# A change to a kernel

A Trainium2 kernel in raw Bass. Each change is traced through the code before it is run; then its result is given, and at the end why.

## The inputs

The reference program's inputs, by name, type and shape:

~~~text
x: float32 [32, 64, 256]
ctx_2048: float32 [32, 64, 256]
L0_ffn_gate_w: float32 [8, 256]
L0_ffn_gate_bias: float32 [8]
L0_ffn_shared_gw: float32 [704, 256]
L0_ffn_shared_dw: float32 [256, 352]
L0_ffn_up_w: float32 [8, 352, 256]
L0_ffn_down_w: float32 [8, 256, 176]
~~~

## The kernel

This version passes the check below. Parts that the changes do not touch are left out, as marked.

~~~python
import concourse.bass as bass
from concourse import mybir
from contextlib import ExitStack
def xattn_moe_kernel(nc, x, ctx_kv, ctx_kvT, up_wT, down_wT, shared_upT, shared_dnT, gate_wT, gate_bias, out):
    F32, F32R, BF16 = mybir.dt.float32, mybir.dt.float32r, mybir.dt.bfloat16
    U32, I32 = mybir.dt.uint32, mybir.dt.int32
    ALU, ACT, AX = mybir.AluOpType, mybir.ActivationFunctionType, mybir.AxisListType
    P = 128
    TOK, D = x.shape
    S = 64
    B2 = P // S
    NT = TOK // P
    DC = D // P
    E = up_wT.shape[1]
    K = 2
    H = up_wT.shape[2] // (2 * DC)
    HS = shared_upT.shape[2] // 2
    SC = -(-HS // P)
# ... lines 19 to 23 left out
    assert P < H <= P + HP
# ... lines 25 to 29 left out
    GT = 2
    GN = GT * P
    NG = NT // GT
    BATCHES = [(0, 4), (4, 8), (8, 12), (12, 16)]
    NL = 4
    slot_rows = nc.dram_tensor("slot_rows", [E * REG + PADT * P, ROW], F32, kind="Internal").ap()
    expert_out = nc.dram_tensor("expert_out", [TRASH + PADT * P, D], F32, kind="Internal").ap()
    with ExitStack() as stack:
        def sb(name, shape, dt=F32):
            return stack.enter_context(nc.sbuf_tensor(name, shape, dt))
# ... lines 40 to 43 left out
        def sem(name):
            return stack.enter_context(nc.semaphore(name))
        bank = [stack.enter_context(nc.psum_tensor(f"bank{i}", [P, 512], F32)) for i in range(8)]
        x_all = sb("x_all", [P, NT, D])
# ... lines 48 to 52 left out
        uph = sb("uph", [P, E, DC * 2 * H], F32R)
        upl, up_raw = shared_place("upl", [P, E, DC * 2 * H])
        dnh = sb("dnh", [P, E, DC * D], F32R)
        dnl, dn_raw = shared_place("dnl", [P, E, DC * D])
# ... lines 57 to 63 left out
        cr = sb("cr", [P, NL, D])
        crT = sb("crT", [P, NL, DC, B2, S])
# ... lines 66 to 70 left out
        att = sb("att", [P, 2, B2 * DC * D])
        vT = sb("vT", [P, 2, DC, B2, S])
        stats = sb("stats", [P, 2, 6])
        stats2 = sb("stats2", [P, 2, 6])
        mv = sb("mv", [P, 2, 2, 2])
# ... lines 76 to 81 stand in the diff
        ri = sb("ri", [P, 2, DC * B2])
        ident = sb("ident", [P, P])
        below = sb("below", [P, P], BF16)
        ones = sb("ones", [P, P], BF16)
        mhalf = sb("mhalf", [P, 2])
# ... lines 87 to 98 left out
        both = sb("both", [P, NT, E], BF16)
# ... lines 100 to 104 left out
        first = sb("first", [P, E])
# ... lines 106 to 121 left out
        vT_flat = vT[:, :, :, :, :].rearrange("p j c b s -> p (j c b s)")
# ... lines 123 to 126 left out
        fidx = z_all[:, :, D + 1:D + 1 + K]
        att_flat = att[:, :, :].rearrange("p j c -> p (j c)")
        cr_flat = cr[:, :, :].rearrange("p j d -> p (j d)")
        xs = [cr_flat[:, i * ROW:(i + 1) * ROW] for i in range(3)]
        ys = [att_flat[:, 3 * ROW + i * D:3 * ROW + (i + 1) * D] for i in range(3)]
# ... lines 132 to 139 stand in the diff
        s_dn = [bank[3][:, 0:D], bank[4][:, 0:D]]
        e_xt = [bank[6][:, 0:D], bank[3][:, 0:D]]
        late_gu = [bank[3], bank[6], bank[1]]
        late_dn = [bank[0][:, 0:D], bank[4][:, 0:D]]
        e_gu = [bank[0], bank[1]]
        e_ht = [bank[5][:, 0:D], bank[4][:, 0:D]]
        e_y = [bank[7][:, 0:D], bank[2][:, 0:D]]
        x_in = [sem(f"x_in{i}") for i in range(5)]
# ... lines 148 to 159 stand in the diff
        z_done = sem("z_done")
        zt_done, zh_done, zl_done = sem("zt_done"), sem("zh_done"), sem("zl_done")
        lg_done, el_done = sem("lg_done"), sem("el_done")
        gw_done, sw_high, sw_low = sem("gw_done"), sem("sw_high"), sem("sw_low")
        up_high, up_low, dn_high, dn_low = sem("up_high"), sem("up_low"), sem("dn_high"), sem("dn_low")
        hi_late, ew_last = sem("hi_late"), sem("ew_last")
        both_done, rank_done = sem("both_done"), sem("rank_done")
        dest_done, tab_done, sent = sem("dest_done"), sem("tab_done"), sem("sent")
        count_done, pads_out = sem("count_done"), sem("pads_out")
        sup_done, ssg_done, shm_done = sem("sup_done"), sem("ssg_done"), sem("shm_done")
        sdn_done, sacc_done = sem("sdn_done"), sem("sacc_done")
        xs_in = [sem(f"xs_in{i}") for i in range(3)]
        yi_done = sem("yi_done")
        ext_done, exh_done, exl_done = sem("ext_done"), sem("exh_done"), sem("exl_done")
        eup_done, esg_done, ehm_done = sem("eup_done"), sem("esg_done"), sem("ehm_done")
        eht_done, ehh_done, ehl_done = sem("eht_done"), sem("ehh_done"), sem("ehl_done")
        edn_done, ey_done = sem("edn_done"), sem("ey_done")
        y_out = [sem(f"y_out{i}") for i in range(3)]
        YG = [(0, 2), (2, 4), (4, 8), (8, 12), (12, 16)]
        yk_in = [sem(f"yk_in{i}") for i in range(len(YG))]
        w_done, y0_done, y1_done, fin_done = sem("w_done"), sem("y0_done"), sem("y1_done"), sem("fin_done")
        hm_pad = sem("hm_pad")
        stored = sem("stored")
        c_dve = sem("c_dve")
        c_pool = sem("c_pool")
        block = stack.enter_context(nc.Block())
        STEPS = range(-3, NT + 3)
        def live(t):
            return 0 <= t < NT
        WARM = 10
        FILL = 4
# ... lines 191 to 193 left out
        def batch(p, part):
            of = [r for r in range(len(BATCHES)) if BATCHES[r][1] - 1 + 4 + part == p]
            return of[0] if of else None
        def sending():
            at = []
            for a, b in BATCHES:
                for t in range(a, b):
                    at.append(max(b + 6, at[-1] + 1 if at else 0))
            return {t: p for t, p in enumerate(at) if p <= NT}
        SEND_STEP = sending()
# ... lines 204 to 217 stand in the diff
            return yk_in[[i for i, (a, b) in enumerate(YG) if a <= t < b][0]], 16
        TAILS = 2
        def tails_after(n):
# ... lines 221 to 233 stand in the diff
        @block.sync
        def _(sp):
            xv = x.rearrange("(t p) d -> t p d", p=P)
            cv = ctx_kv.rearrange("(t p) d -> t p d", p=P)
            tv = ctx_kvT
            def load_x(i):
                a, b = XG[i]
                sp.dma_start(x_all[:, a:b, :], xv[a:b].rearrange("t p d -> p t d")).then_inc(x_in[i], 16)
            def load_rows(p):
                if p >= NL:
                    sp.wait_ge(sc_done, B2 * (p - NL + 1))
                sp.dma_start(cr[:, p % NL, :], cv[p]).then_inc(c_in[p % NL], 16)
            def load_columns(p):
# ... lines 247 to 256 stand in the diff
            load_rows(1)
            load_columns(0)
            load_x(2)
            load_rows(2)
            load_columns(1)
            load_rows(3)
            load_columns(2)
            load_columns(3)
            sp.dma_start(gws[:], gate_wT).then_inc(g_in, 16)
            sp.dma_start(bias[:], gate_bias).then_inc(g_in, 16)
            load_x(3)
            sp.dma_start(su_raw[:, :, :], shared_upT).then_inc(sw_in, 16)
# ... lines 269 to 279 stand in the diff
                    sp.dma_start(rows[:, :, 0:D], no_token[:, :].unsqueeze(1).broadcast_to([P, PADT, D])).then_inc(pads_in, 16)
                    sp.dma_start(rows[:, :, D:ROW], no_place[:, :, :]).then_inc(pads_in, 16)
            def pad_experts():
                sp.wait_ge(pad_row, 5)
                sp.wait_ge(count_done, 1)
                for e in range(E):
                    at = sp.value_load(padrow[0:1, e:e + 1], min_val=0, max_val=E * REG - P)
                    sp.dma_start(slot_rows[bass.ds(at, P), :], pad_tile[:, :]).then_inc(pads_out, 16)
            pad_experts()
            sp.wait_ge(sc_done, B2 * NT)
            sp.wait_ge(sent, 16 * K * NT)
            sp.wait_ge(pads_in, 32)
            sp.wait_ge(pads_out, 16 * E)
            sp.wait_ge(tab_done, 2)
            for t in range(SLOTS):
                if t >= 3:
                    sp.wait_ge(ext_done, t - 2)
                    sp.wait_ge(yi_done, t - 2)
                at = sp.value_load(srow[0:1, t:t + 1], min_val=0, max_val=E * REG + (SPARE - 1) * P)
                sp.dma_start(xs[t % 3], slot_rows[bass.ds(at, P), :]).then_inc(xs_in[t % 3], 16)
            for i in range(3):
                sp.wait_ge(y_out[i], 16 * len(range(i, SLOTS, 3)))
            yv = expert_out[0:TRASH, :].rearrange("(p t k) d -> p t (k d)", t=NT, k=K)
            for i, (a, b) in enumerate(YG):
                sp.dma_start(y_all[:, a:b, :], yv[:, a:b, :]).then_inc(yk_in[i], 16)
            ov = out.rearrange("(t p) d -> t p d", p=P)
            for t in range(NT):
                sp.wait_ge(fin_done, t + 1)
                sp.dma_start(ov[t], x_all[:, t, :]).then_inc(stored, 16)
            sp.wait_ge(stored, 16 * NT)
        @block.gpsimd
        def _(pool):
            def iota(ap, pattern, base, mult):
                return nc.gpsimd.iota(ap, pattern, base=base, channel_multiplier=mult,
                                      allow_small_or_imprecise_dtypes=True)
            nc.gpsimd.memset(mhalf[:], -0.5)
            nc.gpsimd.memset(vscale[:, 0:1], 1.0).then_inc(vs_done, 1)
            nc.gpsimd.memset(vscale[:, 1:2], SCALE ** -2).then_inc(vs_done, 1)
            nc.gpsimd.memset(ident[:], 0.0).then_inc(c_pool, 1)
            pool.wait_ge(c_pool, 1)
            nc.gpsimd.affine_select(out=ident[:], in_=ident[:], compare_op=ALU.not_equal, fill=1.0,
                                    base=0, pattern=[[-1, P]], channel_multiplier=1).then_inc(id_done, 1)
            n_pool = [1]
            def prepare():
                nc.gpsimd.memset(no_token[:], 0.0).then_inc(pad_row, 1)
                nc.gpsimd.memset(no_place[:, :, :], -1.0).then_inc(c_pool, 1)
                n_pool[0] += 1
                pool.wait_ge(c_pool, n_pool[0])
# ... lines 328 to 334 left out
                nc.gpsimd.memset(below[:], 1.0).then_inc(c_pool, 1)
                nc.gpsimd.memset(lower[:], 1.0).then_inc(c_pool, 1)
                n_pool[0] += 2
                pool.wait_ge(c_pool, n_pool[0])
# ... lines 339 to 342 left out
            def make_pad():
                nc.gpsimd.memset(pad_tile[:, 0:D], 0.0).then_inc(c_pool, 1)
                nc.gpsimd.memset(pad_tile[:, D + 1:ROW], -1.0).then_inc(c_pool, 1)
                n_pool[0] += 2
                pool.wait_ge(c_pool, n_pool[0])
                iota(pad_tile[:, D:D + 1], [[0, 1]], TRASH + SPARE * P, 1).then_inc(pad_row, 2)
            def z_tails():
                nc.gpsimd.memset(z_all[:, :, D:ROW], 0.0).then_inc(c_pool, 1)
                n_pool[0] += 1
                pool.wait_ge(c_pool, n_pool[0])
                iota(z_all[:, :, D], [[K, NT]], 0, K * NT).then_inc(ztail_done, 1)
            def gate_split():
                pool.wait_ge(g_in, 32)
                nc.gpsimd.tensor_copy(gwh[:], gws[:]).then_inc(c_pool, 1)
                n_pool[0] += 1
                pool.wait_ge(c_pool, n_pool[0])
# ... lines 359 to 363 left out
            def scatter(t):
                for r, (a, b) in enumerate(BATCHES):
                    if t == a:
                        pool.wait_ge(dest_done, r + 1)
                pool.wait_ge(z_done, t + 1)
# ... lines 369 to 372 left out
            def deviations(p):
                j = p % 2
                n0, n1 = int(not live(p - 1)), 1 + int(live(p + 3))
                if live(p - 3):
                    pool.wait_ge(z_done, p - 2)
# ... lines 378 to 384 stand in the diff
                if k >= 2:
                    pool.wait_ge(out_done, k - 1)
                pool.wait_ge(sum_done, k + 1)
                nc.gpsimd.tensor_tensor(vT[:, j, :, :, :].rearrange("p c b s -> p (c b) s"),
                                        crT[:, k % NL, :, :, :].rearrange("p c b s -> p (c b) s"),
                                        ri[:, j, :].unsqueeze(2).broadcast_to([P, DC * B2, S]),
                                        ALU.mult).then_inc(vt_done, 1)
            def expert_low(e):
                pool.wait_ge(up_high, e + 1)
                nc.gpsimd.tensor_tensor(upl[:, e, :], up_raw[:, e, :], uph[:, e, :].bitcast(F32),
                                        ALU.subtract).then_inc(up_low, 1)
            for p in STEPS:
                if live(p):
# ... lines 398 to 407 stand in the diff
                if p == -2:
                    gate_split()
                if 1 <= p < DC + 1:
                    shared_low(p - 1)
                if p == -1:
# ... lines 413 to 423 left out
            for t in range(NT):
                pool.wait_ge(y1_done, t + 1)
                pool.wait_ge(y0_done, t + 1)
                nc.gpsimd.tensor_tensor(x_all[:, t, :], x_all[:, t, :], y_all[:, t, D:2 * D],
                                        ALU.add).then_inc(fin_done, 1)
        @block.scalar
        def _(act):
            def copy(o, i):
                return nc.scalar.activation(o, i, ACT.Copy)
            def shared_piece(n):
                if n < NG * SC:
                    m = CHUNK[n % SC]
                    act.wait_ge(sup_done, n + 1)
                    if n >= 2:
                        act.wait_ge(shm_done, n - 1)
                    if n in EARLY:
                        nc.scalar.activation(s_sg[0:m, n % 2, :], gu(n)[0:m, 0:GN], ACT.Tanh,
                                             scale=0.5).then_inc(ssg_done, 1)
# ... lines 442 to 454 stand in the diff
                j = k % 2
                if k >= 2:
                    act.wait_ge(out_done, k - 1)
                act.wait_ge(nb_done, B2 * k + b + 1)
                for c in range(DC):
                    n = c * B2 + b
                    m = (b * DC + c) * D
                    last = nc.scalar.activation(att[:, j, m:m + D], ps_s[j][b][:, c * D:(c + 1) * D],
                                                ACT.Exp, bias=nb[:, j, n:n + 1],
                                                accum_out=rs[:, j, n:n + 1])
                last.then_inc(exp_done, 1)
            def normalised(p):
                j = p % 2
                act.wait_ge(nm_done, p + 4)
                if live(p + 3):
                    k = p + 3
                    if k >= 2:
                        act.wait_ge(sc_done, B2 * (k - 1))
                    nc.scalar.activation(q[:, k % 2, :], x_all[:, k, :], ACT.Identity, bias=nm[:, j, 1:2],
                                         scale=rstd[:, j, 1:2]).then_inc(q_done, 1)
                if live(p - 1):
# ... lines 476 to 478 left out
                    nc.scalar.activation(z_all[:, k, 0:D], x_all[:, k, :], ACT.Identity, bias=nm[:, j, 0:1],
                                         scale=rstd[:, j, 0:1]).then_inc(z_done, 1)
            def from_z_bank(p):
                if live(p - 3):
                    act.wait_ge(zt_done, p - 2)
                if live(p - 4):
                    act.wait_ge(lg_done, p - 3)
                    nc.scalar.activation(el[:, p - 4, :], logits, ACT.Exp, scale=-1.0).then_inc(el_done, 1)
                if live(p - 3):
                    k = p - 3
                    copy(zTh[:, :, k * P:(k + 1) * P], zT.rearrange("p (c t) -> p c t", c=DC)).then_inc(zh_done, 1)
            for p in STEPS:
                if live(p):
# ... lines 492 to 495 left out
                if live(p + 2) or live(p - 2):
# ... lines 497 to 499 left out
                if up_split(p) is not None:
                    expert_high(up_split(p), False)
                if down_split(p) is not None:
                    expert_high(down_split(p), True)
                if after(p) is not None:
                    shared_piece(after(p))
            for s in ESTEPS:
                if s == LATE_SPLIT:
                    split_high(LAST)
                if slot(s):
                    act.wait_ge(ext_done, s + 1)
# ... lines 511 to 516 stand in the diff
                    if t >= 2:
                        act.wait_ge(ehm_done, t - 1)
                    nc.scalar.activation(esg[t % 2], e_gu[t % 2][:, 0:H], ACT.Silu).then_inc(esg_done, 1)
                if slot(s - 2):
                    t = s - 2
# ... lines 522 to 531 left out
                if s == SLOTS + 1:
                    shared_piece(LATE[0])
# ... lines 534 to 539 left out
            for n in LATE[1:]:
                shared_piece(n)
# ... lines 542 to 546 left out
        def _(dve):
# ... lines 548 to 554 left out
            def stats_1(k):
                j = k % 2
                dve.wait_ge(*x_ready(k))
                return mark(nc.vector.bn_stats(stats[:, j, :], x_all[:, k, :]))
            def aggregate(m, st, n):
                dve.wait_ge(c_dve, n)
                return mark(nc.vector.bn_aggr(m, st))
            def plus_eps(p, marks):
                j = p % 2
                n0, n1 = int(not live(p - 1)), 1 + int(live(p + 3))
# ... lines 565 to 582 stand in the diff
                    dve.wait_ge(exp_done, B2 * (k - 1))
                m = nb[:, j, :].rearrange("p (c b) -> p b c", b=B2)
                dve.wait_ge(sc_done, B2 * k + b + 1)
                nc.vector.tensor_reduce(m[:, b, :], ps_s[j][b][:, :].rearrange("p (c d) -> p c d", c=DC),
                                        AX.X, ALU.max, negate=True).then_inc(nb_done, 1)
            def inverse_sums(k):
                if k >= 2:
                    dve.wait_ge(vt_done, k - 1)
                dve.wait_ge(exp_done, B2 * (k + 1))
# ... lines 592 to 598 stand in the diff
            def z_low(k):
                dve.wait_ge(zh_done, k + 1)
                nc.vector.tensor_tensor(zTl[:, :, k * P:(k + 1) * P], zT.rearrange("p (c t) -> p c t", c=DC),
                                        zTh[:, :, k * P:(k + 1) * P].bitcast(F32), ALU.subtract).then_inc(zl_done, 1)
            def route_scores(r):
                a, b = BATCHES[r]
                t, n = slice(a, b), b - a
                dve.wait_ge(el_done, b)
                link(nc.vector.tensor_scalar(sg[:, t, :], el[:, t, :], 1.0, None, ALU.add))
                link(nc.vector.reciprocal(sg[:, t, :], sg[:, t, :]))
                link(nc.vector.tensor_tensor(sbias[:, t, :], sg[:, t, :],
                                             bias[:, :].unsqueeze(1).broadcast_to([P, n, E]), ALU.add))
                for i in range(a, b):
                    last = nc.vector.max(top[:, i, :], sbias[:, i, :])
                link(last)
                for i in range(a, b):
                    last = nc.vector.max_index(tidx[:, i, :], top[:, i, :], sbias[:, i, :])
                link(last)
# ... lines 617 to 619 left out
            def route_pick(r, marked):
                a, b = BATCHES[r]
                t, n = slice(a, b), b - a
                dve.wait_ge(c_dve, marked)
                for k in range(K):
                    last = nc.vector.tensor_tensor(pick[:, k, t, :], iota_e[:, :].unsqueeze(1).broadcast_to([P, n, E]),
                                                   fidx[:, t, k:k + 1].broadcast_to([P, n, E]), ALU.is_equal)
                link(last)
                nc.vector.tensor_tensor(both[:, t, :], pick[:, 0, t, :], pick[:, 1, t, :],
                                        ALU.add).then_inc(both_done, 1)
            def rows(r):
                a, b = BATCHES[r]
                t, n = slice(a, b), b - a
                dve.wait_ge(rank_done, r + 1)
                link(nc.vector.tensor_tensor(rowno[:, t, :], rank[:, a * E:b * E].rearrange("p (t e) -> p t e", e=E),
                                             ebase[:, :].unsqueeze(1).broadcast_to([P, n, E]), ALU.add))
                link(nc.vector.tensor_tensor(hit[:, :, t, :], pick[:, :, t, :],
                                             rowno[:, t, :].unsqueeze(1).broadcast_to([P, K, n, E]), ALU.mult))
                link(nc.vector.tensor_reduce(sbias[:, t, 0:K].rearrange("p t k -> p k t"), hit[:, :, t, :], AX.X, ALU.add))
                nc.vector.tensor_copy(desti[:, :, t], sbias[:, t, 0:K].rearrange("p t k -> p k t")).then_inc(dest_done, 1)
            def pad_rows():
                link(nc.vector.tensor_copy(count[:, :], rank[:, NT * E:(NT + 1) * E]))
                nc.vector.tensor_tensor(padrow[:, :], count[0:1, :], ebase[0:1, :], ALU.add).then_inc(count_done, 1)
            def slot_table():
                link(nc.vector.tensor_tensor(big[:, :, :], count[:, :].unsqueeze(2).broadcast_to([P, E, NT]),
                                             iota_n[:, :].unsqueeze(1).broadcast_to([P, E, NT]), ALU.is_gt))
                link(nc.vector.tensor_reduce(ntile[:, :], big[:, :, :], AX.X, ALU.add))
                link(nc.vector.tensor_tensor(tri[:, :, :], lower[:, :, :],
                                             ntile[:, :].unsqueeze(1).broadcast_to([P, E, E]), ALU.mult))
                link(nc.vector.tensor_reduce(first[:, :], tri[:, :, :], AX.X, ALU.add))
                nc.vector.tensor_scalar(jump[:, 0:E - 1], ntile[:, 0:E - 1], -float(P), float(REG), ALU.mult, ALU.add)
                nc.vector.tensor_scalar(jump[:, E - 1:E], first[:, E - 1:E], float(P), float(REG - K * TOK),
                                        ALU.mult, ALU.add)
                link(nc.vector.tensor_tensor(behind[:, :], ntile[:, :], first[:, :], ALU.add))
                link(nc.vector.tensor_tensor(past[:, :, :], tileno[:, :].unsqueeze(2).broadcast_to([P, SLOTS, E]),
                                             behind[:, :].unsqueeze(1).broadcast_to([P, SLOTS, E]), ALU.is_ge))
                link(nc.vector.tensor_tensor(leap[:, :, :], past[0:1, :, :],
                                             jump[0:1, :].unsqueeze(1).broadcast_to([1, SLOTS, E]), ALU.mult))
                nc.vector.tensor_reduce(eslot[:, :], past[:, :, :], AX.X, ALU.add)
                link(nc.vector.tensor_reduce(leap_sum[:, :], leap[:, :, :], AX.X, ALU.add))
                nc.vector.tensor_scalar(tab[:, :], eslot[0:1, :], float(E - 1), None, ALU.min).then_inc(tab_done, 1)
                nc.vector.tensor_tensor(srow[:, :], leap_sum[:, :], slotbase[:, :], ALU.add).then_inc(tab_done, 1)
            def weights():
                for k in range(K):
                    last = nc.vector.tensor_tensor([top, el][k][:, :, :], pick[:, k, :, :], sg[:, :, :], ALU.mult)
                link(last)
                for k in range(K):
                    last = nc.vector.tensor_reduce(wk[:, k, :], [top, el][k][:, :, :], AX.X, ALU.add)
                link(last)
                link(nc.vector.tensor_tensor(wsum[:, 0, :], wk[:, 0, :], wk[:, 1, :], ALU.add))
                link(nc.vector.reciprocal(wsum[:, 1, :], wsum[:, 0, :]))
                for k in range(K):
                    last = nc.vector.tensor_tensor(wk[:, k, :], wk[:, k, :], wsum[:, 1, :], ALU.mult)
                last.then_inc(w_done, 1)
            def shared_piece(n):
                if n < NG * SC:
                    m = CHUNK[n % SC]
                    dve.wait_ge(ssg_done, n + 1)
                    h = s_hm[0:m, n // SC % 2, n % SC, :]
                    if n % SC == 0 and n // SC >= 2:
                        dve.wait_ge(sdn_done, GT * (n // SC - 1))
                    g, u = gu(n)[0:m, 0:GN], gu(n)[0:m, GN:2 * GN]
                    if n in EARLY:
                        link(nc.vector.scalar_tensor_tensor(s_sg[0:m, n % 2, :], s_sg[0:m, n % 2, :], 1.0, u, ALU.add, ALU.mult))
                        nc.vector.scalar_tensor_tensor(h, s_sg[0:m, n % 2, :], 0.5, g,
                                                       ALU.mult, ALU.mult).then_inc(shm_done, 1)
                    else:
                        nc.vector.tensor_tensor(h, s_sg[0:m, n % 2, :], u, ALU.mult).then_inc(shm_done, 1)
                for t in DOWNS.get(n - 1, []):
                    shared_add(t)
            def shared_add(t):
                dve.wait_ge(sdn_done, t + 1)
                nc.vector.tensor_tensor(x_all[:, t, :], dn(t), x_all[:, t, :], ALU.add).then_inc(sacc_done, 1)
# ... lines 693 to 695 left out
            def down_low(e):
                dve.wait_ge(dn_high, e + 1)
                nc.vector.tensor_tensor(dnl[:, e, :], dn_raw[:, e, :], dnh[:, e, :].bitcast(F32),
                                        ALU.subtract).then_inc(dn_low, 1)
            def split_low(e, part):
                dve.wait_ge(hi_late, part + 1)
                low, raw, high = [(upl, up_raw, uph), (dnl, dn_raw, dnh)][part]
# ... lines 703 to 705 left out
            def routing(p):
                r = batch(p, 2)
                if r is not None:
                    rows(r)
                r = batch(p, 0)
                if r is not None:
                    n_top[r] = route_scores(r)
                r = batch(p, 1)
                if r is not None:
                    route_pick(r, n_top[r])
            def statistics(p):
                marks = []
                if live(p + 3):
                    n_1 = stats_1(p + 3)
                if live(p - 1):
                    n_2 = stats_2(p - 1)
                if live(p - 3):
                    z_low(p - 3)
                if live(p + 3):
                    marks.append(aggregate(mv[:, p % 2, 1, :], stats[:, (p + 3) % 2, :], n_1))
                if live(p - 1):
                    marks.append(aggregate(mv[:, p % 2, 0, :], stats2[:, (p - 1) % 2, :], n_2))
                return marks
            for p in STEPS:
                if live(p):
                    inverse_sums(p)
                if live(p + 1):
                    maxima(p + 1, 0)
                    maxima(p + 1, 1)
                if live(p - 1):
                    add_attention(p - 1)
                n_mv = statistics(p)
                if n_mv:
                    plus_eps(p, n_mv)
                if p == 1:
                    dve.wait_ge(const_done, 8)
                routing(p)
                if 0 <= p < DC:
# ... lines 744 to 760 stand in the diff
                if slot(s):
                    dve.wait_ge(exh_done, s + 1)
                    nc.vector.tensor_tensor(xl[:, s % 2, :], e_xt[s % 2], xh[:, s % 2, :].bitcast(F32),
                                            ALU.subtract).then_inc(exl_done, 1)
# ... lines 765 to 770 stand in the diff
                    if t >= 2:
                        dve.wait_ge(eht_done, t - 1)
                    nc.vector.tensor_tensor(hm[:, t % 2, 0:H], esg[t % 2], e_gu[t % 2][:, H:2 * H], ALU.mult)
                    nc.vector.tensor_tensor(hm[:, t % 2, P + HP:H + HP], esg[t % 2][:, P:H], e_gu[t % 2][:, H + P:2 * H],
                                            ALU.mult).then_inc(ehm_done, 1)
# ... lines 776 to 783 left out
                if s == LATE_SPLIT + 3:
                    weights()
            def add_first(t):
# ... lines 787 to 789 left out
                dve.wait_ge(sacc_done, t + 1)
                nc.vector.scalar_tensor_tensor(x_all[:, t, :], y_all[:, t, 0:D], wk[:, 0, t:t + 1],
                                               x_all[:, t, :], ALU.mult, ALU.add).then_inc(y0_done, 1)
            for n in LATE:
                shared_piece(n)
# ... lines 795 to 800 left out
        def _(pe):
            mm = nc.tensor.matmul
            def three(o, parts):
                for n, (ah, al, bh, bl) in enumerate(parts):
                    mm(o, ah, bh, start=(n == 0), stop=False)
                    mm(o, ah, bl, start=False, stop=False)
                    last = mm(o, al, bh, start=False, stop=(n == len(parts) - 1))
                return last
            def scores(k):
                j = k % 2
                pe.wait_ge(q_done, k + 1)
                pe.wait_ge(c_in[k % NL], 16 * (k // NL + 1))
                if k >= 2:
                    pe.wait_ge(exp_done, B2 * (k - 1))
                for c in range(DC):
                    e = slice(c * P, (c + 1) * P)
                    for b in range(B2):
                        r = slice(b * S, (b + 1) * S)
                        last = mm(ps_s[j][b][:, c * D:(c + 1) * D], cr[r, k % NL, e], q[r, j, :],
                                  start=True, stop=True)
                        if c == DC - 1:
                            last.then_inc(sc_done, 1)
# ... lines 823 to 834 stand in the diff
                if live(p - 4):
                    k = p - 4
                    pe.wait_ge(zl_done, k + 1)
                    if k >= 1:
                        pe.wait_ge(el_done, k)
                    if k == 0:
                        pe.wait_ge(gw_done, 1)
                    t = slice(k * P, (k + 1) * P)
                    three(logits, [(zTh[:, c, t], zTl[:, c, t], gwh[:, c * E:(c + 1) * E], gwl[:, c * E:(c + 1) * E])
                                   for c in range(DC)]).then_inc(lg_done, 1)
                if live(p - 3):
                    k = p - 3
                    pe.wait_ge(z_done, k + 1)
                    for c in range(DC):
                        last = nc.tensor.transpose(zT[:, c * P:(c + 1) * P], z_all[:, k, c * P:(c + 1) * P], ident[:])
                    last.then_inc(zt_done, 1)
            def ranks(r):
                pe.wait_ge(both_done, r + 1)
                if r >= 1:
                    pe.wait_ge(dest_done, r)
                for t in range(*BATCHES[r]):
                    mm(rank[:, t * E:(t + 1) * E], below[:], both[:, t, :], start=(t == 0), stop=False,
                       skip_group_check=True)
                    n = NT - t
                    last = mm(rank[:, (t + 1) * E:(NT + 1) * E], ones[:],
                              both[:, t:t + 1, :].broadcast_to([P, n, E]), start=False, stop=(t == NT - 1),
                              skip_group_check=True)
                last.then_inc(rank_done, 1)
            def shared_up(g, c):
                n, m = SC * g + c, CHUNK[c]
# ... lines 865 to 871 stand in the diff
                t = slice(g * GN, (g + 1) * GN)
                for h in range(2):
                    f = slice(h * HS + c * P, h * HS + c * P + m)
                    last = three(gu(n)[0:m, h * GN:(h + 1) * GN],
                                 [(suh[:, d, f], sul[:, d, f], zTh[:, d, t], zTl[:, d, t]) for d in range(DC)])
                last.then_inc(sup_done, 1)
            def shared_down(t):
                g, i = divmod(t, GT)
                pe.wait_ge(shm_done, SC * (g + 1))
                if t == 0:
                    pe.wait_ge(sd_in, 16)
                if t >= 2:
                    pe.wait_ge(sacc_done, t - 1)
                s = slice(i * P, (i + 1) * P)
                for c, m in enumerate(CHUNK):
                    last = mm(dn(t), s_hm[0:m, g % 2, c, s], sd[0:m, c, :], start=(c == 0), stop=(c == SC - 1))
                last.then_inc(sdn_done, 1)
            def shared_piece(n):
                piece_up(n)
                piece_downs(n)
            def piece_up(n):
                if n < NG * SC:
                    shared_up(n // SC, n % SC)
# ... lines 895 to 915 stand in the diff
                if live(p):
# ... lines 917 to 934 stand in the diff
                    pe.wait_ge(exl_done, t + 1)
                    o = e_gu[j][:, 0:2 * H]
                    w = [[b[:, bass.ds(expert[t], 1), c * 2 * H:(c + 1) * 2 * H].rearrange("p a f -> p (a f)")
                          for b in (uph, upl)] for c in range(DC)]
                    three(o, [(xh[:, j, c * P:(c + 1) * P], xl[:, j, c * P:(c + 1) * P], w[c][0], w[c][1])
                              for c in range(DC)]).then_inc(eup_done, 1)
# ... lines 941 to 946 stand in the diff
                    last.then_inc(eht_done, 1)
# ... lines 948 to 953 stand in the diff
                    mm(e_y[j], hh[:, j, 0:P], w[0][1], start=False, stop=False)
                    mm(e_y[j], hl[:, j, :], w[0][0], start=False, stop=False)
                    mm(e_y[j], hh[:, j, P:2 * P], w[1][0], start=False, stop=False)
                    mm(e_y[j], hh[:, j, P:2 * P], w[1][1], start=False, stop=True).then_inc(edn_done, 1)
                if s == SLOTS + 1:
                    piece_up(LATE[0])
            piece_downs(LATE[0])
            for n in LATE[1:]:
                shared_piece(n)
def kernel(x, ctx_2048, L0_ffn_gate_w, L0_ffn_gate_bias, L0_ffn_shared_gw, L0_ffn_shared_dw, L0_ffn_up_w,
# ... lines 964 to 970 left out
    P = 128
    E, D, H = down_w.shape
    HS = sdw.shape[1]
    DC, SC = D // P, -(-HS // P)
    up_wT = np.ascontiguousarray(up_w.transpose(2, 0, 1).reshape(DC, P, E, 2 * H).transpose(1, 2, 0, 3))
    down_wT = np.zeros((P, E, DC, D), x.dtype)
    for c in range(DC):
        h = down_w[:, :, c * P:min(H, (c + 1) * P)]
        down_wT[0:h.shape[2], :, c, :] = h.transpose(2, 0, 1)
        if c == DC - 1:
            down_wT[P // 2:P // 2 + h.shape[2], :, c, :] = h.transpose(2, 0, 1)
# ... lines 982 to 989 left out
    S = x.shape[1]
    ctx_kvT = np.ascontiguousarray(ctx_kv.reshape(-1, P // S, S, DC, P).transpose(0, 4, 3, 1, 2)).reshape(-1, P, D)
    arrays = {"x": x.reshape(-1, D), "ctx_kv": ctx_kv.reshape(-1, D), "ctx_kvT": ctx_kvT, "up_wT": up_wT.reshape(P, E, -1),
              "down_wT": down_wT.reshape(P, E, -1), "shared_upT": shared_upT, "shared_dnT": shared_dnT,
# ... lines 994 to 1001 left out
~~~

## The check

Each version is built for the chip and then run in the instruction-level simulator with its race detector on. The run must end, and the outputs must be finite and agree with the reference within bounds. A version can fail by a data race, a semaphore race, a deadlock, NaN or inf, wrong values, a read of memory that it has not written, or a refusal by the build. The simulator fills memory that was never written with NaN and refuses most reads of bytes that still belong to an earlier tile. The race detector takes semaphore waits and drains, with what follows from them, as order. Queue order serves between TensorE's matmuls and transposes, except in the row-tile case below; on another engine it does not order a compute instruction's write after an earlier compute instruction's read, whatever the distance. It also counts as data races, when nothing orders them, two engines on one PSUM bank and 32-partition quadrant, reads included; two matmuls from different row tiles of one tiling mode into one bank and quadrant; and two Pool instructions in which different Q7 cores both read or both write the same 16 partitions, the cores being counted from each operand's start partition. A wait on an engine's compute instruction covers its earlier compute instructions. Most reads of SBUF or PSUM bytes last written under another tensor's name are refused, padding included.

## Change 1, to the kernel above

~~~diff
--- before.py
+++ after.py
@@ -76,6 +76,7 @@
         ve = sb("ve", [P, 2, 2])
         rstd = sb("rstd", [P, 2, 2])
         nm = sb("nm", [P, 2, 2])
+        neg = sb("neg", [P, 2, 2])
         vscale = sb("vscale", [P, 2])
         nb = sb("nb", [P, 2, DC * B2])
         rs = sb("rs", [P, 2, DC * B2])
@@ -132,8 +133,8 @@
         esg = [att_flat[:, 3 * (ROW + D) + i * H:3 * (ROW + D) + (i + 1) * H] for i in range(2)]
         hm = q
         ps_s = [[bank[0], bank[1]], [bank[2], bank[3]]]
-        warm = bank[4][:, 0:P]
-        ps_o = bank[5][:, 0:D]
+        warm = [bank[4][:, D:D + P], bank[5][:, D:D + P]]
+        ps_o = [bank[4][:, 0:D], bank[5][:, 0:D]]
         zT, logits = bank[6][:, 0:D], bank[6][:, D:D + E]
         rank = bank[7][:, 0:(NT + 1) * E]
         s_gu = [bank[0], bank[1], bank[2]]
@@ -148,12 +149,12 @@
         c_in = [sem(f"c_in{i}") for i in range(NL)]
         t_in = [sem(f"t_in{i}") for i in range(NL)]
         g_in, sw_in, sd_in, pads_in = sem("g_in"), sem("sw_in"), sem("sd_in"), sem("pads_in")
-        ew_in = [sem(f"ew_in{i}") for i in range(E // 2)]
+        ew_in = [sem(f"ew_in{i}") for i in range(E)]
         const_done = sem("const_done")
         id_done, vs_done = sem("id_done"), sem("vs_done")
         pad_row = sem("pad_row")
         ztail_done = sem("ztail_done")
-        var_done, rstd_done, nm_done = sem("var_done"), sem("rstd_done"), sem("nm_done")
+        var_done, nm_done = sem("var_done"), sem("nm_done")
         q_done, sum_done = sem("q_done"), sem("sum_done")
         sc_done, nb_done, exp_done = sem("sc_done"), sem("nb_done"), sem("exp_done")
         vt_done, out_done, x1_done = sem("vt_done"), sem("out_done"), sem("x1_done")
@@ -204,14 +205,16 @@
         PIECES = range(NG * SC + SC)
         PAUSE = SC * (NG - 3) + 1
         EARLY, LATE = range(PAUSE), range(PAUSE, len(PIECES))
-        STEPS = range(STEPS.start, NT + PAUSE)
+        STEPS = range(STEPS.start, NT + PAUSE - 1)
         def after(p):
             return p - NT if p >= NT else None
         DOWNS = {n: [] for n in PIECES}
         for t in range(NT):
             DOWNS[SC * (t // GT) + t % GT + SC + 1].append(t)
         def gu(n):
-            return (s_gu if n in EARLY else late_gu)[n % 3]
+            return bank[7] if n == PAUSE - 1 else (s_gu if n in EARLY else late_gu)[n % 3]
+        EARLY_DOWNS = sum(len(DOWNS[n]) for n in EARLY)
+        assert not DOWNS[PAUSE - 1]
         def dn(t):
             return (s_dn if any(t in DOWNS[n] for n in EARLY) else late_dn)[t % 2]
         def y_ready(t):
@@ -221,13 +224,13 @@
             i = n - PAUSE - 4
             return range(min(TAILS * i, NT - GT), min(TAILS * (i + 1), NT - GT)) if i >= 0 else range(0)
         FIRST_SPLIT, LAST = DC + 1, E - 1
-        LATE_SPLIT = 2
+        LATE_SPLIT = 6
         def up_split(p):
             e = p - FIRST_SPLIT
             return e if 0 <= e < LAST else None
         def down_split(p):
-            e, odd = divmod(p - FIRST_SPLIT - 1, 2)
-            return e if 0 <= e < LAST and not odd else None
+            e = p - NT - GT
+            return e if 0 <= e < LAST else None
         ESTEPS = range(SLOTS + 3)
         def slot(t):
             return 0 <= t < SLOTS
@@ -247,10 +250,9 @@
                 if p >= NL:
                     sp.wait_ge(vt_done, p - NL + 1)
                 sp.dma_start(crT[:, p % NL, :, :, :].rearrange("p c b s -> p (c b s)"), tv[p]).then_inc(t_in[p % NL], 16)
-            def expert_weights(i):
-                es = slice(2 * i, 2 * i + 2)
-                sp.dma_start(up_raw[:, es, :], up_wT[:, es, :]).then_inc(ew_in[i], 16)
-                sp.dma_start(dn_raw[:, es, :], down_wT[:, es, :]).then_inc(ew_in[i], 16)
+            def expert_weights(e):
+                sp.dma_start(up_raw[:, e, :], up_wT[:, e, :]).then_inc(ew_in[e], 16)
+                sp.dma_start(dn_raw[:, e, :], down_wT[:, e, :]).then_inc(ew_in[e], 16)
             load_x(0)
             load_rows(0)
             load_x(1)
@@ -269,11 +271,11 @@
             for p in range(NL, NT):
                 load_rows(p)
                 load_columns(p)
-                if p < NL + E // 2:
+                if p < NL + E:
                     expert_weights(p - NL)
                 if p == NL:
                     load_x(4)
-                if p == NL + E // 2:
+                if p == NL + E:
                     sp.dma_start(sd[:, :, :], shared_dnT).then_inc(sd_in, 16)
                     sp.wait_ge(pad_row, 3)
                     rows = slot_rows[E * REG:E * REG + PADT * P, :].rearrange("(t p) c -> p t c", p=P)
@@ -378,7 +380,10 @@
                 if live(p + 1):
                     pool.wait_ge(q_done, p + 2)
                 pool.wait_ge(var_done, p + 4)
-                nc.gpsimd.tensor_tensor(rstd[:, j, n0:n1], ve[:, j, n0:n1], mhalf[:, n0:n1], ALU.pow).then_inc(rstd_done, 1)
+                nc.gpsimd.tensor_tensor(rstd[:, j, n0:n1], ve[:, j, n0:n1], mhalf[:, n0:n1], ALU.pow).then_inc(c_pool, 1)
+                n_pool[0] += 1
+                pool.wait_ge(c_pool, n_pool[0])
+                nc.gpsimd.tensor_tensor(nm[:, j, n0:n1], neg[:, j, n0:n1], rstd[:, j, n0:n1], ALU.mult).then_inc(nm_done, 1)
             def values(k):
                 j = k % 2
                 pool.wait_ge(t_in[k % NL], 16 * (k // NL + 1))
@@ -398,10 +403,12 @@
                     values(p)
                 if up_split(p - 1) is not None:
                     expert_low(up_split(p - 1))
+                if not live(p) and (live(p - 1) or live(p + 3)):
+                    deviations(p)
                 for t in range(NT):
                     if SEND_STEP.get(t) == p:
                         scatter(t)
-                if live(p - 1) or live(p + 3):
+                if live(p):
                     deviations(p)
                 if p == -3:
                     prepare()
@@ -442,13 +449,13 @@
                     else:
                         nc.scalar.activation(s_sg[0:m, n % 2, :], gu(n)[0:m, 0:GN], ACT.Silu).then_inc(ssg_done, 1)
             def expert_high(e, down):
-                act.wait_ge(ew_in[e // 2], 32)
+                act.wait_ge(ew_in[e], 32)
                 if down:
                     copy(dnh[:, e, :], dn_raw[:, e, :]).then_inc(dn_high, 1)
                 else:
                     copy(uph[:, e, :], up_raw[:, e, :]).then_inc(up_high, 1)
             def split_high(e):
-                act.wait_ge(ew_in[e // 2], 32)
+                act.wait_ge(ew_in[e], 32)
                 copy(uph[:, e, :], up_raw[:, e, :]).then_inc(hi_late, 1)
                 copy(dnh[:, e, :], dn_raw[:, e, :]).then_inc(hi_late, 1)
             def exponentials(k, b):
@@ -511,6 +518,8 @@
                     if s >= 2:
                         act.wait_ge(eup_done, s - 1)
                     copy(xh[:, s % 2, :], e_xt[s % 2]).then_inc(exh_done, 1)
+                if s == 0:
+                    shared_piece(PAUSE - 1)
                 if slot(s - 1):
                     t = s - 1
                     act.wait_ge(eup_done, t + 1)
@@ -565,18 +574,11 @@
                 dve.wait_ge(c_dve, max(marks))
                 if p == -3:
                     dve.wait_ge(vs_done, 2)
+                if p >= -1:
+                    dve.wait_ge(nm_done, p + 2)
+                nc.vector.tensor_scalar(neg[:, j, n0:n1], mv[:, j, n0:n1, 0], -1.0, None, ALU.mult)
                 nc.vector.scalar_tensor_tensor(ve[:, j, n0:n1], mv[:, j, n0:n1, 1], EPS, vscale[:, n0:n1],
                                                ALU.add, ALU.mult).then_inc(var_done, 1)
-            def minus_means(p):
-                j = p % 2
-                n0, n1 = int(not live(p - 1)), 1 + int(live(p + 3))
-                if live(p - 3):
-                    dve.wait_ge(z_done, p - 2)
-                if live(p + 1):
-                    dve.wait_ge(q_done, p + 2)
-                dve.wait_ge(rstd_done, p + 4)
-                nc.vector.scalar_tensor_tensor(nm[:, j, n0:n1], mv[:, j, n0:n1, 0], -1.0, rstd[:, j, n0:n1],
-                                               ALU.mult, ALU.mult).then_inc(nm_done, 1)
             def maxima(k, b):
                 j = k % 2
                 if k >= 2:
@@ -592,7 +594,7 @@
                 nc.vector.reciprocal(ri[:, k % 2, :], rs[:, k % 2, :]).then_inc(sum_done, 1)
             def add_attention(k):
                 dve.wait_ge(out_done, k + 1)
-                nc.vector.tensor_tensor(x_all[:, k, :], ps_o, x_all[:, k, :], ALU.add).then_inc(x1_done, 1)
+                nc.vector.tensor_tensor(x_all[:, k, :], ps_o[k % 2], x_all[:, k, :], ALU.add).then_inc(x1_done, 1)
             def stats_2(k):
                 dve.wait_ge(x1_done, k + 1)
                 return mark(nc.vector.bn_stats(stats2[:, k % 2, :], x_all[:, k, :]))
@@ -744,17 +746,15 @@
                     shared_high(p)
                 if down_split(p - 1) is not None:
                     down_low(down_split(p - 1))
-                if n_mv:
-                    minus_means(p)
                 if batch(p, 2) == len(BATCHES) - 1:
                     pad_rows()
                 if after(p):
                     shared_piece(after(p) - 1)
                 if batch(p - 1, 2) == len(BATCHES) - 1:
                     slot_table()
-            shared_piece(PAUSE - 1)
-            dve.wait_ge(sc_done, B2 * NT)
-            nc.vector.memset(hm[:, :, H:D], 0.0).then_inc(hm_pad, 1)
+                    dve.wait_ge(sc_done, B2 * NT)
+                    nc.vector.memset(hm[:, :, H:D], 0.0).then_inc(hm_pad, 1)
+            shared_piece(PAUSE - 2)
             for s in ESTEPS:
                 if LATE_SPLIT < s <= LATE_SPLIT + 2:
                     split_low(LAST, s - LATE_SPLIT - 1)
@@ -765,6 +765,8 @@
                     dve.wait_ge(xs_in[s % 3], 16 * (s // 3 + 1))
                     nc.vector.scalar_tensor_tensor(yi[:, s:s + 1], xs[s % 3][:, D + K:D + K + 1], eslot[:, s:s + 1],
                                                    xs[s % 3][:, D:D + 1], ALU.is_equal, ALU.add).then_inc(yi_done, 1)
+                if s == 0:
+                    shared_piece(PAUSE - 1)
                 if slot(s - 1):
                     t = s - 1
                     dve.wait_ge(esg_done, t + 1)
@@ -823,12 +825,10 @@
             def attend(k):
                 j = k % 2
                 pe.wait_ge(vt_done, k + 1)
-                if k >= 1:
-                    pe.wait_ge(x1_done, k)
                 for b in range(B2):
                     for c in range(DC):
                         m = (b * DC + c) * D
-                        last = mm(ps_o[b * S:(b + 1) * S, :], vT[:, j, c, b, :], att[:, j, m:m + D],
+                        last = mm(ps_o[j][b * S:(b + 1) * S, :], vT[:, j, c, b, :], att[:, j, m:m + D],
                                   start=(c == 0), stop=(c == DC - 1))
                 last.then_inc(out_done, 1)
             def z_bank(p):
@@ -865,7 +865,10 @@
                 if n == 0:
                     pe.wait_ge(sw_low, DC)
                     pe.wait_ge(exp_done, B2 * NT)
-                if n >= 3:
+                if n == PAUSE - 1:
+                    pe.wait_ge(dest_done, len(BATCHES))
+                    pe.wait_ge(count_done, 1)
+                elif n >= 3:
                     pe.wait_ge(shm_done, n - 2)
                 if c == 0:
                     pe.wait_ge(zl_done, GT * (g + 1))
@@ -895,21 +898,23 @@
             def piece_downs(n):
                 for t in DOWNS[n]:
                     shared_down(t)
-            def keep_warm(n, first=False):
+            def keep_warm(n, j):
                 for i in range(n):
-                    mm(warm, ident[:], ident[:], start=first and i == 0, stop=False, skip_group_check=True)
+                    mm(warm[j], ident[:], ident[:], start=(i == 0), stop=False, skip_group_check=True)
             pe.wait_ge(id_done, 1)
-            keep_warm(WARM, first=True)
+            keep_warm(WARM, 0)
             for p in STEPS:
                 if live(p + 1):
                     scores(p + 1)
                 if p == 3:
                     pe.wait_ge(const_done, 8)
+                if after(p) is not None:
+                    shared_piece(after(p))
                 z_bank(p)
                 if live(p):
-                    keep_warm(FILL)
-                if after(p) is not None:
-                    shared_piece(after(p))
+                    if p >= 2:
+                        pe.wait_ge(x1_done, p - 1)
+                    keep_warm(FILL, p % 2)
                 r = batch(p - 1, 1)
                 if r is not None:
                     ranks(r)
@@ -917,18 +922,22 @@
                     attend(p)
             pe.wait_ge(tab_done, 2)
             pe.wait_ge(up_low, LAST)
-            pe.wait_ge(dn_low, LAST)
-            pe.wait_ge(hm_pad, 1)
             expert = {}
             for s in ESTEPS:
                 if slot(s):
+                    if s < 2:
+                        pe.wait_ge(*((el_done, NT) if s == 0 else (sacc_done, EARLY_DOWNS)))
                     pe.wait_ge(xs_in[s % 3], 16 * (s // 3 + 1))
                     for c in range(DC):
                         last = nc.tensor.transpose(e_xt[s % 2][:, c * P:(c + 1) * P], xs[s % 3][:, c * P:(c + 1) * P],
                                                    ident[:])
                     last.then_inc(ext_done, 1)
+                if s == 0:
+                    shared_piece(PAUSE - 1)
                 if slot(s - 1):
                     t, j = s - 1, (s - 1) % 2
+                    if t < 2:
+                        pe.wait_ge(shm_done, PAUSE - 1 if t else PAUSE - 2)
                     if t == TOK // P:
                         pe.wait_ge(ew_last, 2)
                     expert[t] = pe.value_load(tab[0:1, t:t + 1], min_val=0, max_val=E - 1)
@@ -941,6 +950,9 @@
                 if slot(s - 2):
                     t = s - 2
                     pe.wait_ge(ehm_done, t + 1)
+                    if t == 0:
+                        pe.wait_ge(hm_pad, 1)
+                        pe.wait_ge(x1_done, NT)
                     for c in range(DC):
                         last = nc.tensor.transpose(e_ht[t % 2][:, c * P:(c + 1) * P], hm[:, t % 2, c * P:(c + 1) * P],
                                                    ident[:])
@@ -948,6 +960,9 @@
                 if slot(s - 3):
                     t, j = s - 3, (s - 3) % 2
                     pe.wait_ge(ehl_done, t + 1)
+                    if t == 0:
+                        pe.wait_ge(dn_low, LAST)
+                        pe.wait_ge(shm_done, PAUSE)
                     w = [[b[:, bass.ds(expert[t], 1), c * D:(c + 1) * D].rearrange("p a f -> p (a f)")
                           for b in (dnh, dnl)] for c in range(DC)]
                     mm(e_y[j], hh[:, j, 0:P], w[0][0], start=True, stop=False)
~~~

### Trace

1. Hunks in order.
- New SBUF tile `neg` [P,2,2].
- `warm` becomes two regions, columns D:D+P of banks 4 and 5; `ps_o` becomes two regions, columns 0:D of banks 4 and 5.
- `ew_in` gets one semaphore per expert; `rstd_done` is removed.
- STEPS ends one step earlier; `gu(PAUSE-1)` moves to bank 7; `EARLY_DOWNS` and an assert are added.
- `LATE_SPLIT` 2 to 6; `down_split` moves to steps NT+GT onward.
- SP loads one expert per p; the `sd` and pad block moves to p == NL+E.
- Pool computes `nm` from `neg` and `rstd`, increments `nm_done`; `deviations` placement changes.
- ACT waits `ew_in[e]`; `shared_piece(PAUSE-1)` moves to s == 0.
- DVE writes `neg`; `minus_means` goes; `ps_o[k % 2]`; the `hm` memset moves after `slot_table`; last shared piece moves to s == 0.
- PE: `attend` loses its `x1_done` wait; new waits in `shared_up`; `keep_warm` per bank; shared piece ahead of `z_bank`; new waits in the expert loop.

2. Sizes. BATCHES gives NT = 16, NG = 8. `ps_s` holds DC*D columns in a 512-column bank, so D = 256, DC = 2. The old `late_gu` order and the new assert fit SC = 3: PAUSE = 16, DOWNS keys are 3g+4 and 3g+5, and 15 is neither, so the assert holds. Keys up to 14 give EARLY_DOWNS = 8 (t = 0..7). E = 8 is assumed below; NL+E = 12 lies inside the SP loop.

3. `neg`, `nm`, `rstd`. DVE step p writes `neg[:, j]` then `ve`, whose increment of `var_done` covers `neg`. Pool waits `var_done, p + 4`, writes `rstd`, waits `c_pool`, writes `nm`, increments `nm_done` to p+4. Can `neg` overwrite what Pool step p-2 reads? `dve.wait_ge(nm_done, p + 2)` is that step's count, for p >= -1. ACT's reads of `nm` and `rstd` at step p-2 (q of p+1, z of p-3) are covered by Pool's waits `q_done, p + 2` and `z_done, p - 2`. The rewrite of `mv[:, j]` at p+2 follows the DVE wait `nm_done, p+3` at step p+1, which follows `var_done` of step p+1, later than both reads. All operands are in SBUF, start at partition 0, so Pool is legal. `deviations` still runs for p = -3..16, 20 times.

4. `ps_o` and `warm`. PE at step p waits `x1_done, p - 1`, meaning add_attention(p-2) finished reading bank 4+p%2, then warms and attends into it. p = 2: waits 1, add_attention(0), bank 4. p = 15: waits 14, add_attention(13), bank 5. DVE reads `ps_o[(p-1)%2]`, the other bank, meanwhile. `keep_warm` opens with start=True and `attend` restarts at c == 0 afterwards, so no open group loses its bits. The initial warm-up precedes attend(0) in PE order.

5. Later users of banks 4 and 5. `s_dn[1]` (bank 4) first written for t = 1 after `shm_done` 3, far behind add_attention(14) on DVE. `e_ht[0]` (bank 5) gets `x1_done, NT`; ACT's hh copy of slot t-2 is implied by the down matmul's `ehl_done` wait in the previous s.

6. Shared piece before `z_bank`. Step 16: piece 0 needs `zl_done` 2, long met. `ranks(3)`: batch(p,1) = 3 at p = 20, so PE step 21, after piece 5. Piece 5 waits `shm_done` 3 (piece 2, DVE step 19). DVE `route_pick(3)` at step 20 precedes its shared piece. `rows(3)` at DVE step 21 waits `rank_done` 4; PE piece 5's downs (t = 1) wait `shm_done` 3 only. No cycle. `down_split` runs p = 18..24, `down_low` 19..25, inside STEPS ending at 30.

7. `hm` memset. `hm = q`; at DVE step 22 it waits `sc_done` 32, after the last PE read of `q`. Readers wait `hm_pad` at t == 0. Ordered.

8. Piece 15 in bank 7. PE waits `dest_done` 4 and `count_done` 1, covering DVE's reads of `rank`. Its `zl_done` wait asks 12. ACT and DVE handle it at s == 0, after PE issues it at s == 0; counts `ssg_done` 16, `shm_done` 16 keep their order since DVE runs `shared_piece(PAUSE - 2)` first. `e_y[0]` (bank 7) at t == 0 waits `shm_done, PAUSE`. `e_gu[0]` bank 0 last held piece 12, wait 14; `e_gu[1]` bank 1 held piece 13, wait 15. `e_y[1]` bank 2 held piece 14, covered by 16.

9. `e_xt[1]` bank 3: `sacc_done` 8 covers all early adds. `e_xt[0]` bank 6 at s == 0 waits `el_done, NT`. Does it also cover DVE's `z_low(15)` read of `zT` in bank 6? logits(15) waited `zl_done` 16 before `lg_done`, and `el_done` 16 follows. ACT's zTh copy precedes `zl_done`. Closed.

10. Expert-phase aliases. `xs` lies in `cr`, loaded after `sc_done` 32 as before. `ys`, `esg` lie in `att`, last read by attend(15); ACT reaches them after PE transposes queued later. Where `xh`, `xl`, `hh`, `hl`, `s_sg`, `s_hm` and `pad_tile` live is left out (lines 48-70, 100-104, 106-126). Piece 15 at s == 0 reads `zTh`, `zTl`, `suh`, `sul` while ACT and DVE write `xh`, `xl` for slot 0; an overlap cannot be tested from the printed lines. The old dropped waits `dn_low` and `hm_pad` are restored at first use.

11. `LATE_SPLIT` 6: `split_low` at s = 7, 8 gives `ew_last` 2; PE waits it at t == 16, s = 17. Can a slot below 16 use expert LAST? Slots are packed by expert; `jump[:, E-1]` arithmetic and this wait are unchanged, so only timing shifts, and 8 < 17 causes no cycle. `weights()` moves to s = 9, within ESTEPS.

12. SP order. `expert_weights(e)` issues at p = 4+e after `load_columns(p)` waits `vt_done, p-3`, i.e. values(e). ACT needs expert e at step 3+e, Pool at 4+e: values(e) is at Pool step e, so no cycle. `ew_in[e]` is waited at its full 32. `sd` loads at p = 12, needed at piece 4. Four more semaphores, one fewer.

13. Pool reorder: for live p the order is unchanged; for p = 16 `deviations` precedes `scatter`. SEND_STEP: batch 0 at 10..13, batch 1 at 14, 15, 16. scatter(6) at step 16 waits `dest_done` 2, from rows(1) at DVE step 13. Order is harmless.

14. Weighing. No certain fault shows in the printed lines. The riskiest new access is `keep_warm` and `attend` writing the bank DVE read two steps earlier, closed by `pe.wait_ge(x1_done, p - 1)`; next is `e_y[0]` over piece 15 in bank 7, closed by `pe.wait_ge(shm_done, PAUSE)`. Residual risk lies in unprinted aliases at s == 0, which would show as a race. The forecast is a pass.

Verdict before the run: it passes the check (chance of passing: 62 in 100).

### Result

The version passed the check. It also gave the right result on a Trainium2 chip.

## Why change 1 passed

A near version failed with a data race:

~~~text
PsumBankConflict: PSUM bank conflict (core 0): PE WRITE(bank5) and the earlier DVE READ(bank5) both use PSUM bank 5, partitions 0-31, and nothing orders them: the earlier instruction is DVE instruction #26 and engine PE is only synchronized with DVE instructions through #23.
Prior Instruction I-2403 : DVE TensorTensor wait:S[out_done]>=1 out=[dt.float32@x_all_set:[[4096, 128], [1, 256]]] in=[dt.float32@bank5_set:[[512, 128], [1, 256]], dt.float32@x_all_set:[[4096, 128], [1, 256]]] op=AluOpType.add  update:S[x1_done]++1
[cut]
~~~

From that version to this one:

~~~diff
--- before.py
+++ after.py
@@ -134,6 +134,6 @@
         hm = q
         ps_s = [[bank[0], bank[1]], [bank[2], bank[3]]]
-        warm = bank[4][:, 0:P]
-        ps_o = [bank[5][:, 0:D], bank[5][:, D:2 * D]]
+        warm = [bank[4][:, D:D + P], bank[5][:, D:D + P]]
+        ps_o = [bank[4][:, 0:D], bank[5][:, 0:D]]
         zT, logits = bank[6][:, 0:D], bank[6][:, D:D + E]
         rank = bank[7][:, 0:(NT + 1) * E]
@@ -826,6 +826,4 @@
                 j = k % 2
                 pe.wait_ge(vt_done, k + 1)
-                if k >= 2:
-                    pe.wait_ge(x1_done, k - 1)
                 for b in range(B2):
                     for c in range(DC):
@@ -901,9 +899,9 @@
                 for t in DOWNS[n]:
                     shared_down(t)
-            def keep_warm(n, first=False):
+            def keep_warm(n, j):
                 for i in range(n):
-                    mm(warm, ident[:], ident[:], start=first and i == 0, stop=False, skip_group_check=True)
+                    mm(warm[j], ident[:], ident[:], start=(i == 0), stop=False, skip_group_check=True)
             pe.wait_ge(id_done, 1)
-            keep_warm(WARM, first=True)
+            keep_warm(WARM, 0)
             for p in STEPS:
                 if live(p + 1):
@@ -915,5 +913,7 @@
                 z_bank(p)
                 if live(p):
-                    keep_warm(FILL)
+                    if p >= 2:
+                        pe.wait_ge(x1_done, p - 1)
+                    keep_warm(FILL, p % 2)
                 r = batch(p - 1, 1)
                 if r is not None:
~~~

The riskiest place is the attention output in PSUM. The change loosens TensorE's wait, so `attend(p)` may run while DVE's `add_attention(p - 1)` still reads. The deciding rule is in the Trainium skill, "PSUM — Partial Sum Buffer": two engines in one bank and quadrant collide even at different columns. The message agrees with it.

The near version had `ps_o = [bank[5][:, 0:D], bank[5][:, D:2 * D]]` and `pe.wait_ge(x1_done, k - 1)` from k = 2. Its prior instruction I-2403 waits `out_done` >= 1, reads bank5 and increments `x1_done`, so it is `add_attention(0)`. The PE write is likely `attend(1)`, which had no `x1_done` wait. The columns were disjoint, but the bank was shared.

Here `ps_o = [bank[4][:, 0:D], bank[5][:, 0:D]]` puts neighbouring tiles in different banks: `add_attention(0)` reads bank 4 while step 1 writes bank 5. The wait keeps its count, as `pe.wait_ge(x1_done, p - 1)`. It now stands before `keep_warm(FILL, p % 2)`, because `warm` shares those banks. At p = 2 it asks for 1, so `add_attention(0)` has left bank 4; at p = 15 it asks for 14.

The original kernel also kept `ps_o` in bank 5, protected by the tighter `pe.wait_ge(x1_done, k)`.

The trace in hindsight. The forecast was right. Step 4 decided it.

Step 3 is false at "which follows `var_done` of step p+1": `nm_done` p+3 is Pool step p-1's count and follows step p-1's `var_done`. The `mv` rewrite is ordered by `dve.wait_ge(c_dve, n)` in `aggregate`.

Step 13 is false at "scatter(6) at step 16 waits `dest_done` 2": that wait stands under `if t == a`, so `scatter(4)` at step 14 issues it.

Step 14's "two steps earlier" holds for the tile, not for the step: DVE runs `add_attention(p - 2)` at its step p-1.

Step 2 guessed SC = 3 and E = 8; the message's 4096 and 256 confirm NT = 16, D = 256. Steps 5, 10 and 11 rested on left-out lines. The pass settles step 10's alias doubt for the race detector.

To carry over. When a PSUM output is double-buffered so that TensorE waits two tiles back instead of one, check that the two buffers lie in different banks, not in different columns of one bank and quadrant. Check also that the wait stands before the first TensorE write into the reused bank, warm-up matmuls included.
